# A change to a kernel

A Trainium2 kernel in raw Bass. Each change is traced through the code before it is run; then its result is given, and at the end why.

## The inputs

From the reference program:

~~~python
kernel_name = 'mk_xattn_ffn_d2_seqx_r8_2a8dde'
~~~

The reference program's inputs, by name, type and shape:

~~~text
x: float32 [2, 512, 128]
ctx_1024: float32 [2, 154, 128]
mask_BxS2_bk0: bool [2, 154]
L0_xattn_Wq: float32 [128, 128]
L0_xattn_bq: float32 [128]
L0_xattn_Wk: float32 [128, 128]
L0_xattn_bk: float32 [128]
L0_xattn_Wv: float32 [128, 128]
L0_xattn_bv: float32 [128]
L0_xattn_Wo: float32 [128, 128]
L0_xattn_bo: float32 [128]
L0_xattn_gamma: float32 [128]
L0_xattn_beta: float32 [128]
L0_ffn_wf: float32 [128, 128]
L0_ffn_uf: float32 [128, 128]
L0_ffn_bf: float32 [128]
L0_ffn_wi: float32 [128, 128]
L0_ffn_ui: float32 [128, 128]
L0_ffn_bi: float32 [128]
L0_ffn_wc: float32 [128, 128]
L0_ffn_uc: float32 [128, 128]
L0_ffn_bc: float32 [128]
L0_ffn_wo: float32 [128, 128]
L0_ffn_uo: float32 [128, 128]
L0_ffn_bo: float32 [128]
L0_ffn_in_c: float32 [128]
L1_xattn_Wq: float32 [128, 128]
L1_xattn_bq: float32 [128]
L1_xattn_Wkv: float32 [128, 256]
L1_xattn_bkv: float32 [256]
L1_xattn_Wo: float32 [128, 128]
L1_xattn_bo: float32 [128]
L1_ffn_Wg: float32 [128, 8]
L1_ffn_bg: float32 [8]
L1_ffn_W1: float32 [8, 128, 256]
L1_ffn_b1: float32 [8, 256]
L1_ffn_W2: float32 [8, 256, 128]
L1_ffn_b2: float32 [8, 128]
~~~

## The kernel

This version passes the check below. Parts that the changes do not touch are left out, as marked.

~~~python
from contextlib import ExitStack
import concourse.bass as bass
from concourse import mybir
P = 128
NB = 2
NJ = 4
T = NJ * P
TK = 154
KB = 32
TKP = P + KB
KR = TK - P
H = 16
HD = P // H
HG = 4
HQ = H // HG
GW = 32
HALVES = ((0, 9), (9, 7))
E = 8
HC = 2
BP = 64
EPS_LN = 1e-5
EPS_DEN = 1e-6
MASKED = -3e38
QK_SCALE = float(HD) ** -0.5
SLOTS = ((0, 0), (0, 1), (1, 0), (1, 1), (0, 2), (2, 0))
ROW_MASK = len(SLOTS) * HD
ROW_MAX = ROW_MASK + 1
ROWS_SCORE = ROW_MASK + 1
ROWS_ALL = ROW_MAX + 3
F32 = mybir.dt.float32
F32R = mybir.dt.float32r
BF16 = mybir.dt.bfloat16
U8 = mybir.dt.uint8
U32 = mybir.dt.uint32
ALU = mybir.AluOpType
ACT = mybir.ActivationFunctionType
AX = mybir.AxisListType
W_CTX = ("k0", "v0", "v1", "k1")
W_FFN = ("wf", "wi", "wc", "uf", "ui", "uc", "wo", "uo")
C_BQ0, C_BF, C_BI, C_BC, C_INC, C_BOF, C_BK1, C_BQ1, C_B1 = 0, 1, 2, 3, 4, 5, 6, 7, 8
N_COLS = C_B1 + E * HC
R_BO0, R_GAMMA, R_BETA, R_BO1, R_BG = 0, P, 2 * P, 3 * P, 4 * P
R_BK0, R_BV0, R_BV1 = R_BG + E, R_BG + E + P, R_BG + E + 2 * P
N_ROWS = R_BV1 + P
LN_X, LN_R, LN_X1, LN_X2, LN_X3 = range(5)
N_LN = 5
NJ_DVE = 2
T_NORM0, T_NORM1, T_NORM2, T_NORM3, T_TURN, T_PROJ, T_IN, T_GATE, T_COMB = range(9)
TAIL_UNITS = {6: T_NORM0, 7: T_NORM1, 8: T_NORM2, 9: T_NORM3, 11: T_TURN, 13: T_PROJ, 16: T_IN, 18: T_GATE}
TAIL_PE = {0: (T_NORM0, T_NORM1), 1: (T_NORM2, T_NORM3), 2: (T_TURN,), 3: (T_PROJ,), 5: (T_IN,), 6: (T_GATE,),
           7: (T_COMB,)}
TAIL_ACT = {2: (T_PROJ,), 5: (T_IN,), 6: (T_GATE,), 7: (T_COMB,)}
TAIL_DVE = {0: (T_NORM0, T_NORM1), 1: (T_NORM2, T_NORM3), 3: (T_PROJ,), 4: (T_IN,), 6: (T_GATE,)}
TAIL_LN = 4
LN_X3_UNIT = 13
SPLIT = (("AP", "AP", "DP", "--", "AD"), ("AP", "--", "DP", "--", "AD"))
LAG = 4
def two_blocks(nc, x, ctxt, mask, w_ctx, w_l0, w_ffn, w_l1, cols, rows, w1, w2, b2, out):
    with ExitStack() as ctx:
        def sb(name, shape, dt=F32):
            return ctx.enter_context(nc.sbuf_tensor(name, shape, dt))
        bank = [ctx.enter_context(nc.psum_tensor(f"bank{i}", [P, 512], F32)) for i in range(8)]
        def sem(name):
            return ctx.enter_context(nc.semaphore(name))
        x_t = sb("x_t", [P, NB, NJ, P])
        ctx_t = sb("ctx_t", [P, NB, TKP])
        ctx_rep = sb("ctx_rep", [P, NB, HG, KB])
        mask_u = sb("mask_u", [1, NB, TKP], U8)
        mask_b = sb("mask_b", [1, NB, TKP], BF16)
        wc_s = sb("wc_s", [P, 4 * P])
        w0_s = sb("w0_s", [P, 2 * P])
        wf_s = sb("wf_s", [P, 8 * P])
        w3_s = sb("w3_s", [P, 2 * P + E])
        col = sb("col", [P, N_COLS])
        row = sb("row", [P, N_ROWS])
        w1_s = sb("w1_s", [P, E, HC * P])
        w2_s = w1_s[:].rearrange("p e (c d) -> p e c d", c=HC)
        w1_h = sb("w1_h", [P, E, HC * P], F32R)
        w1_l = sb("w1_l", [P, E, HC * P], F32R)
        w2_h = sb("w2_h", [P, E, HC, P], F32R)
        w2_l = sb("w2_l", [P, E, HC, P], F32R)
        b2_s = sb("b2_s", [3 * E, P])
        b2_r = sb("b2_r", [3 * E, P])
        b2_part = sb("b2_part", [3 * E, 3, P], BF16)
        pick_e = sb("pick_e", [3 * E, E, P], BF16)
        ident = sb("ident", [P, P])
        ident_b = sb("ident_b", [P, P], BF16)
        ones_b = sb("ones_b", [3, T], BF16)
        ones_f = sb("ones_f", [1, P])
        m_half = sb("m_half", [P, NJ])
        iota_u = sb("iota_u", [P, E], U32)
        iota_f = sb("iota_f", [P, E])
        bq0_1 = sb("bq0_1", [P, 1])
        bq0_neg = sb("bq0_neg", [P, 1])
        gate0 = sb("gate0", [P, 3])
        gate1 = sb("gate1", [P, 3])
        c0_half = sb("c0_half", [P, 1])
        eps_den = sb("eps_den", [P, 1])
        v_done = sb("v_done", [1, 1])
        o_done = sb("o_done", [1, 1])
        stats = sb("stats", [P, N_LN, NB, NJ, 6])
        mv = sb("mv", [P, N_LN, NB, NJ, 2])
        vare = sb("vare", [P, N_LN, NB, NJ])
        rstd = sb("rstd", [P, N_LN, NB, NJ])
        neg_mean = sb("neg_mean", [P, N_LN, NB, NJ])
        mean_rstd = sb("mean_rstd", [P, N_LN, NB, NJ])
        k0 = sb("k0", [P, NB, 2, P])
        k0_b = sb("k0_b", [P, NB, 2, P])
# ... lines 109 to 147 left out
        v1f = k0_e
        v_a = sb("v_a", [P, NB, HQ, HG, HG * GW], F32R)
        v_b = sb("v_b", [P, NB, HQ, HG * GW], F32R)
        nmax = sb("nmax", [P, NB, NJ, H])
        nm_r1 = sb("nm_r1", [P, NB, NJ, H])
        nm_part = [sb(f"nm_part{k}", [P, NB, NJ, 3, n], BF16) for k, (_, n) in enumerate(HALVES)]
        nm_f = [sb(f"nm_f{k}", [3 * n, T], BF16) for k, (_, n) in enumerate(HALVES)]
        NPR = NB * 3
        prob = g_act[:].rearrange("p s g t -> p (s g) t")
        prob_h, prob_l = hid_h, hid_l
        o_ev = ((q_m[:, 0], q_m[:, 1], q_e[:, 0], q_e[:, 1]), (a_f[:, 0], a_f[:, 1], cell[:, 0], cell[:, 1]))
        o_sum = r_t[:].rearrange("p b j d -> p b (j d)").rearrange("p b (q n d) -> p b q n d", q=HQ, d=HD)
        rsum = sb("rsum", [P, NB, HQ, NJ * HG])
        o_t = z_n
        o_f = z_f
# ... lines 163 to 183 left out
        NCB = 3
        comb_b = w1_s[:].rearrange("p e h -> p (e h)")[:, 0:NCB * T].rearrange("p (n t) -> p n t", t=T)
        NH = NPR
# ... lines 187 to 276 left out
        pv_mm = sem("pv_mm")
        o_ev_ready = sem("o_ev_ready")
        o_normed = sem("o_normed")
        o_summed = sem("o_summed")
        o_turned = sem("o_turned")
        o_ready = sem("o_ready")
        o_tr = sem("o_tr")
        o_f_ready = sem("o_f_ready")
        att1_mm = sem("att1_mm")
        x2_bo_ready = sem("x2_bo_ready")
        x3_ready = sem("x3_ready")
        w_hi = sem("w_hi")
        w_lo = sem("w_lo")
        e_ready = sem("e_ready")
        e_tr = sem("e_tr")
        e_f_ready = sem("e_f_ready")
        e_h_ready = sem("e_h_ready")
        e_l_ready = sem("e_l_ready")
        logit_mm = sem("logit_mm")
        gap_ready = sem("gap_ready")
        gap_exp = sem("gap_exp")
        comb_ready = sem("comb_ready")
        comb_tr = sem("comb_tr")
        comb_f_ready = sem("comb_f_ready")
        comb_b_mm = sem("comb_b_mm")
        comb_b_ready = sem("comb_b_ready")
        h1_mm = sem("h1_mm")
        hid_full = sem("hid_full")
        weighted = sem("weighted")
        hid_hi = [sem(f"hid_hi{c}") for c in range(HC)]
        hid_lo_pool = sem("hid_lo_pool")
        hid_lo_dve = sem("hid_lo_dve")
        y_mm = sem("y_mm")
        y_f_ready = sem("y_f_ready")
        y_tr = sem("y_tr")
        res_ready = sem("res_ready")
        stored = sem("stored")
        UPB = H + HQ
        UNITS = [(hq, i) for hq in range(HQ) for i in range(HG + 1)]
        UNITS_ALL = NB * UPB
        RING = (0, 1, 6, 7)
        PV = (4, 5)
        TB = (2, 3)
        XP = ((4, 5), (2, 3))
        GROUPS = [(b, k, j, g, min(3, h0 + n - g)) for b in range(NB) for k, (h0, n) in enumerate(HALVES)
                  for j in range(NJ) for g in range(h0, h0 + n, 3)]
        END = [[sum(v[:2] <= (b, k) for v in GROUPS) for k in range(2)] for b in range(NB)]
        ITEMS = []
        for n in range(END[0][0], len(GROUPS)):
            ITEMS.append(n)
            for b in range(NB):
                for k in range(2):
                    if n + 1 == END[b][k] + 2:
                        ITEMS.append((b, k))
        ITEMS.append((1, 1))
        ALONE = 7
        PER_UNIT = {u: 2 if u % 3 == 2 else 1 for u in range(UNITS_ALL)}
        def items_after(u):
            lo = ALONE + sum(PER_UNIT[v] for v in range(u)) if u >= 0 else 0
            return range(lo, min(len(ITEMS), lo + (PER_UNIT[u] if u >= 0 else ALONE)))
        def bank_of(n):
            return RING[n % 4] if n < END[0][0] else TB[ITEMS.index(n) % 2]
        def hi_by(u):
            return SPLIT[u // UPB][u % UPB % (HG + 1)][0]
        def lo_by(u):
            return SPLIT[u // UPB][u % UPB % (HG + 1)][1]
        def hi_counts(n):
            at = [hi_by(u) for u in range(n)]
            return at.count("A"), at.count("D")
        def p_lo_counts(n):
            at = [lo_by(u) for u in range(n)]
            return at.count("P"), at.count("D")
        def lo_on_pool(e, c):
            return c == 0 or e % 2 == 0
        def lo_counts(n):
            at = [lo_on_pool(v // HC % E, v % HC) for v in range(n)]
            return sum(at), n - sum(at)
        def wait_both(engine, sem_a, sem_b, counts):
            for s_, n in zip((sem_a, sem_b), counts):
                if n:
                    engine.wait_ge(s_, n)
        block = ctx.enter_context(nc.Block())
        @block.sync
        def _(sp):
            for b in range(NB):
                sp.dma_start(x_t[:, b], x[b].rearrange("(p j) d -> p j d", j=NJ)).then_inc(ld_x[b], 16)
            sp.dma_start(row[:], rows.partition_broadcast(P)).then_inc(ld_row, 16)
            sp.dma_start(w0_s[:], w_l0).then_inc(ld_w0, 16)
            sp.dma_start(wf_s[:], w_ffn).then_inc(ld_wf, 16)
            sp.dma_start(w3_s[:], w_l1).then_inc(ld_w3, 16)
            for p in range(3):
                sp.dma_start(b2_s[p * E:(p + 1) * E], b2).then_inc(ld_b2, 16)
            sp.dma_start(w1_s[:], w1.rearrange("e d h -> d e h")).then_inc(ld_w1, 16)
            sp.wait_ge(mask_ready, 1)
            for b in range(NB):
                sp.dma_start(q_stack[BP * b + ROW_MASK:BP * b + ROW_MASK + 1],
                             ones_b[0:1, :].rearrange("p (o t) -> p o t", o=1).broadcast_to([1, H, T]))\
                  .then_inc(q_stacked[b], 16)
                sp.dma_start(k_stack[BP * b + ROW_MAX:BP * b + ROW_MAX + 3],
                             ones_b[:, 0:TKP].rearrange("p (o t) -> p o t", o=1).broadcast_to([3, H, TKP]))\
                  .then_inc(k_stacked[b], 16)
            sp.wait_ge(k_parts, 1)
            for b in range(NB):
                for s, (_, kp) in enumerate(SLOTS):
                    sp.dma_start(k_stack[BP * b + HD * s:BP * b + HD * s + HD], k_part[:, b, kp])\
                      .then_inc(k_stacked[b], 16)
                sp.dma_start(k_stack[BP * b + ROW_MASK:BP * b + ROW_MASK + 1],
                             mask_b[0:1, b:b + 1, :].broadcast_to([1, H, TKP])).then_inc(k_stacked[b], 16)
            for b in range(NB):
                for part in range(3):
# ... lines 387 to 401 left out
        def _(pool):
            steps = [0]
            def link(ins):
                steps[0] += 1
                ins.then_inc(pool_step, 1)
                pool.wait_ge(pool_step, steps[0])
# ... lines 408 to 414 left out
            def rstd_of(n, b):
                k = n * NB + b
                pool.wait_ge(var_ready, k + 1)
                link(pool.tensor_tensor(rstd[:, n, b], vare[:, n, b], m_half[:], ALU.pow))
                pool.tensor_tensor(mean_rstd[:, n, b], neg_mean[:, n, b], rstd[:, n, b], ALU.mult)\
                    .then_inc(rstd_ready, 1)
            def weight_lo(k):
                pool.wait_ge(w_hi, k + 1)
                w, h, lo = (w1_s, w1_h, w1_l) if k < 4 else (w2_s, w2_h, w2_l)
                s = slice(2 * (k % 4), 2 * (k % 4) + 2)
                pool.tensor_tensor(lo[:, s], w[:, s], h[:, s].bitcast(F32), ALU.subtract).then_inc(w_lo, 1)
            def add_rows(dst, src, off, b, done):
                v = row[:, off:off + P].rearrange("p (o d) -> p o d", o=1).broadcast_to([P, NJ, P])
                pool.tensor_tensor(dst[:, b], src[:, b], v, ALU.add).then_inc(done, 1)
# ... lines 429 to 469 left out
            def rows_of(k):
                return ident[0:3 * E, k * E:(k + 1) * E].rearrange("p (e o) -> p e o", o=1)\
                    .broadcast_to([3 * E, E, P])
# ... lines 473 to 481 left out
            def hidden_lo(b, e):
                for c in range(HC):
                    if not lo_on_pool(e, c):
                        continue
                    g = (b * E + e) * HC + c
                    pool.wait_ge(hid_hi[c], b * E + e + 1)
                    if g >= NH:
                        pool.wait_ge(y_mm, (g - NH) // HC + 1)
                    pool.tensor_tensor(hid_l[:, g % NH], hid[:, g % NH], hid_h[:, g % NH].bitcast(F32),
                                       ALU.subtract).then_inc(hid_lo_pool, 1)
            for u in range(UNITS_ALL):
                if u == UPB + LN_X3_UNIT:
                    rstd_of(LN_X3, 0)
                if lo_by(u) != "P":
                    continue
                n_act, n_dve = hi_counts(u + 1)
                if hi_by(u) == "A":
                    pool.wait_ge(prob_hi_act, n_act)
                else:
                    pool.wait_ge(prob_hi_dve, n_dve)
                if u >= NPR:
# ... lines 503 to 512 left out
        def _(act):
# ... lines 514 to 517 left out
            def copy_out(src, dst, ready, n, done):
                act.wait_ge(ready, n)
                nc.scalar.activation(dst, src, ACT.Copy).then_inc(done, 1)
            def weight_hi(k):
                act.wait_ge(ld_w1 if k < 4 else ld_w2, 16)
                w, h = (w1_s, w1_h) if k < 4 else (w2_s, w2_h)
                s = slice(2 * (k % 4), 2 * (k % 4) + 2)
                nc.scalar.activation(h[:, s], w[:, s], ACT.Copy).then_inc(w_hi, 1)
            def values_out(b):
                act.wait_ge(v0_ready, b + 1)
                nc.scalar.activation(v1[:, b, 0], bank[b][:, 2 * P:3 * P], ACT.Copy)
                nc.scalar.activation(v1[:, b, 1], bank[2 + b][:, 2 * P:3 * P], ACT.Copy).then_inc(v1_ready, 1)
            def normalise(n, b, src, dst, ready, first=NJ_DVE):
                act.wait_ge(rstd_ready, n * NB + b + 1)
                for j in range(first, NJ):
                    last = nc.scalar.activation(dst[:, b, j], src(b, j), ACT.Identity,
                                                bias=mean_rstd[:, n, b, j:j + 1], scale=rstd[:, n, b, j:j + 1])
                last.then_inc(ready, 1)
            def key_exp(b):
                act.wait_ge(k0_neg, b + 1)
                nc.scalar.activation(k0_e[:, b], k0_m[:, b], ACT.Exp).then_inc(k0_exp, 1)
            def query_exp(b):
                act.wait_ge(q0_mm, b + 1)
                if b == 0:
                    act.wait_ge(bq0_ready, 1)
                nc.scalar.activation(q_m[:, b], bank[6 + b][:], ACT.Relu, bias=bq0_neg[:], scale=-1.0)\
                  .then_inc(q0_neg, 1)
                act.wait_ge(q0_neg, b + 1)
                nc.scalar.activation(q_e[:, b], q_m[:, b], ACT.Exp, scale=-1.0).then_inc(q0_exp, 1)
            def denominator(b):
                act.wait_ge(kv0_ready, b + 1)
                act.wait_ge(q0_ready, b + 1)
                nc.scalar.activation(den[:, b], q0[:, b], ACT.Identity, bias=eps_den[:],
                                     scale=kv0[:, b, P:P + 1]).then_inc(den_ready, 1)
# ... lines 552 to 581 left out
            for step in range(NB):
                bias = gate0 if step == 0 else gate1
                for g in range(3):
                    if step == 0 and g == 2:
                        copy_out(bank[7][:], z_f[:, 1], z_tr, 2, z_f_ready)
                    act.wait_ge(gates_mm, 3 * step + g + 1)
                    nc.scalar.activation(g_act[:, step, g], bank[3 * step + g][:], ACT.Tanh,
                                         bias=bias[:, g:g + 1], scale=1.0 if g == 2 else 0.5).then_inc(gates_act, 1)
            for b in range(NB):
                act.wait_ge(h_mm, b + 1)
# ... lines 592 to 598 left out
            def max_out(b, k):
                n = 3 * HALVES[k][1]
                if b == 1:
                    act.wait_ge(nm_stacked[0][k], 16)
                src = bank[TB[ITEMS.index((b, k)) % 2]]
                copy_out(src[0:n, 0:T // 2].bitcast(BF16), nm_f[k][:], nm_tr, 2 * b + k + 1, nm_f_ready)
            def exps(u):
                act.wait_ge(st_mm, u + 1)
                if u >= NPR:
                    if hi_by(u - NPR) == "-":
                        act.wait_ge(pv_mm, u - NPR + 1)
                    else:
                        wait_both(act, prob_lo_pool, prob_lo_dve, p_lo_counts(u - NPR + 1))
                nc.scalar.activation(prob[:, u % NPR], bank[RING[u % 4]][:], ACT.Exp).then_inc(prob_ready, 1)
            def prob_hi(u):
                if hi_by(u) == "A":
                    act.wait_ge(prob_ready, u + 1)
                    if u >= NPR:
                        act.wait_ge(pv_mm, u - NPR + 1)
                    nc.scalar.activation(prob_h[:, u % NPR], prob[:, u % NPR], ACT.Copy).then_inc(prob_hi_act, 1)
            def group_out(m):
                b, hq = divmod(m, HQ)
                act.wait_ge(pv_mm, b * UPB + (hq + 1) * (HG + 1))
                nc.scalar.activation(o_ev[b][hq], bank[PV[m % 2]][:], ACT.Copy).then_inc(o_ev_ready, 1)
            def tail(b, piece):
                first = bank[TB[0]][:]
                if piece == T_PROJ:
                    copy_out(first, o_f[:, b], o_tr, b + 1, o_f_ready)
                elif piece == T_IN:
                    copy_out(first, e_h[:, b], e_tr, b + 1, e_h_ready)
                    nc.scalar.activation(e_f[:, b], first, ACT.Copy).then_inc(e_f_ready, 1)
                elif piece == T_GATE:
                    act.wait_ge(gap_ready, b + 1)
                    nc.scalar.activation(gap_e[:, b], gap[:, b], ACT.Exp).then_inc(gap_exp, 1)
                elif piece == T_COMB:
                    copy_out(bank[TB[0]][0:3 * E, 0:T // 2].bitcast(BF16), comb_f[:, b], comb_tr, b + 1,
                             comb_f_ready)
            def spread_comb(n):
                b = n // E
                act.wait_ge(comb_b_mm, n + 1)
                if n >= NCB:
                    act.wait_ge(weighted, (n - NCB + 1) * HC)
                nc.scalar.activation(comb_b[:, n % NCB], bank[XP[b][1]][:], ACT.Copy).then_inc(comb_b_ready, 1)
            def hidden(n):
                b, e = divmod(n, E)
                for c in range(HC):
                    g = n * HC + c
                    act.wait_ge(h1_mm, g + 1)
                    if g >= NH:
                        act.wait_ge(y_mm, (g - NH) // HC + 1)
                        n_pool, n_dve = lo_counts(g - NH + 1)
                        act.wait_ge(hid_lo_pool, n_pool)
                        if n_dve:
                            act.wait_ge(hid_lo_dve, n_dve)
                    v = e * HC + c
                    nc.scalar.activation(hid[:, g % NH], bank[RING[g % 4]][:], ACT.Relu,
                                         bias=col[:, C_B1 + v:C_B1 + v + 1], scale=1.0).then_inc(hid_full, 1)
            def hidden_hi(n):
                g = n * HC + 1
                act.wait_ge(weighted, g + 1)
                nc.scalar.activation(hid_h[:, g % NH], hid[:, g % NH], ACT.Copy).then_inc(hid_hi[1], 1)
            act.wait_ge(q_stacked[1], 16 * (len(SLOTS) + 1))
            for u in range(-1, UNITS_ALL + LAG + 1):
                if 0 <= u < UNITS_ALL:
                    exps(u)
                if 0 <= u - 1 < UNITS_ALL:
                    prob_hi(u - 1)
                if u < UNITS_ALL:
                    for i in items_after(u):
                        if isinstance(ITEMS[i], tuple):
                            max_out(*ITEMS[i])
                m, late = divmod(u - LAG - 1, HG + 1)
                if late == HG and m >= 0:
                    group_out(m)
                if u - UPB in TAIL_UNITS:
                    tail(0, TAIL_UNITS[u - UPB])
            tail(0, T_COMB)
            for n in range(NB * E + 1):
                if n < NB * E:
                    spread_comb(n)
                    hidden(n)
                if n >= 1:
                    hidden_hi(n - 1)
                for k in TAIL_ACT.get(n, ()):
                    tail(1, k)
                if n == E + 2:
                    copy_out(bank[XP[0][0]][:], y_f[:, 0], y_mm, E, y_f_ready)
            copy_out(bank[XP[1][0]][:], y_f[:, 1], y_mm, NB * E, y_f_ready)
        @block.tensor
        def _(pe):
            def transposes(dst, src, done):
                for j in range(NJ):
                    last = pe.transpose(dst[:, j * P:(j + 1) * P], src[:, j], ident[:])
                last.then_inc(done, 1)
            pe.wait_ge(ld_ctx, 32)
            pe.wait_ge(pad_ready, 1)
            for b in range(NB):
                pe.matmul(bank[b][:, 0:3 * P], ctx_t[:, b, 0:P], wc_s[:, 0:3 * P], start=True, stop=True)\
                  .then_inc(ctx_a_mm, 1)
                if b == 0:
                    pe.wait_ge(ctx_rep_ready, 1)
                pe.matmul(bank[2 + b][:, 0:3 * P], ctx_rep[:, b], wc_s[:, 0:3 * P], start=True, stop=True)\
                  .then_inc(ctx_b_mm, 1)
            pe.wait_ge(consts_ready, 3)
            for b in range(NB):
                pe.wait_ge(a_ready, b + 1)
                pe.wait_ge(a_ready_act, b + 1)
                transposes(bank[6 + b], a_n[:, b], a_tr)
                pe.wait_ge(ld_w0, 16)
                pe.wait_ge(a_f_ready, b + 1)
                pe.matmul(bank[6 + b][:], w0_s[:, 0:P], a_f[:, b], start=True, stop=True).then_inc(q0_mm, 1)
                pe.wait_ge(k0_ready, b + 1)
                pe.wait_ge(v0_ready, b + 1)
                o = bank[4 + b][:, 0:P + 1]
                pe.matmul(o, k0[:, b, 0], v0[:, b, 0], start=True, stop=False)
                pe.matmul(o, k0[0:KR, b, 1], v0[0:KR, b, 1], start=False, stop=True).then_inc(kv0_mm, 1)
            def numerator(b):
                pe.wait_ge(kv0_ready, b + 1)
                pe.wait_ge(q0_ready, b + 1)
                pe.matmul(bank[6 + b][:], kv0[:, b, 0:P], q0[:, b], start=True, stop=True).then_inc(num_mm, 1)
                if b == 0:
                    pe.wait_ge(ones_ready, 1)
                    pe.wait_ge(ld_row, 16)
                for j in range(NJ):
                    o = bank[4 + b][:, j * P:(j + 1) * P]
                    pe.matmul(o, a_f[:, b, j * P:(j + 1) * P], ident[:], start=j == 0, stop=False,
                              skip_group_check=True)
                    pe.matmul(o, ones_f[:], row[0:1, R_BO0:R_BO0 + P], start=False, stop=False,
                              skip_group_check=True)
            def project(b):
                pe.wait_ge(u_ready, b + 1)
                for j in range(NJ):
                    last = pe.matmul(bank[4 + b][:, j * P:(j + 1) * P], u_f[:, b, j * P:(j + 1) * P],
                                     w0_s[:, P:2 * P], start=False, stop=True, skip_group_check=True)
                last.then_inc(att0_mm, 1)
# ... lines 734 to 786 left out
            def scores(n):
                b, _, j, h0, nh = GROUPS[n]
                for i in range(nh):
                    last = pe.matmul(bank[bank_of(n)][:, i * TK:(i + 1) * TK],
                                     q_stack[BP * b:BP * b + ROWS_SCORE, h0 + i, j * P:(j + 1) * P],
                                     k_stack[BP * b:BP * b + ROWS_SCORE, h0 + i, 0:TK], start=True, stop=True)
                last.then_inc(score_mm, 1)
            def max_turn(b, k):
                pe.wait_ge(nm_parts, 2 * b + k + 1)
                nm_ps = bank[TB[ITEMS.index((b, k)) % 2]][0:3 * HALVES[k][1], 0:T // 2].bitcast(BF16)
                for j in range(NJ):
                    last = pe.transpose(nm_ps[:, j * P:(j + 1) * P], nm_part[k][:, b, j], ident_b[:])
                last.then_inc(nm_tr, 1)
            def item(i):
                if i >= 2:
                    before = ITEMS[i - 2]
                    if isinstance(before, tuple):
                        pe.wait_ge(nm_f_ready, 2 * before[0] + before[1] + 1)
                    else:
                        pe.wait_ge(max_taken, before + 1)
                it = ITEMS[i]
                if isinstance(it, tuple):
                    max_turn(*it)
                else:
                    if it == END[0][1]:
                        pe.wait_ge(q_stacked[1], 16 * (len(SLOTS) + 1))
                        pe.wait_ge(k_stacked[1], 16 * (len(SLOTS) + 2))
                    scores(it)
            def st(u):
                b, n = divmod(u, UPB)
                hq, i = UNITS[n]
                pe.wait_ge(nm_stacked[b][0], 16)
                if hq * HG + (i if i < HG else HG - 1) >= HALVES[1][0]:
                    pe.wait_ge(nm_stacked[b][1], 16)
                if u < 4:
                    pe.wait_ge(max_taken, END[0][0])
                else:
                    pe.wait_ge(prob_ready, u - 3)
                o = bank[RING[u % 4]]
                if i < HG:
                    last = pe.matmul(o[:], k_stack[BP * b:BP * b + ROWS_ALL, hq * HG + i, 0:P],
                                     q_stack[BP * b:BP * b + ROWS_ALL, hq * HG + i], start=True, stop=True)
                else:
                    for g in range(HG):
                        last = pe.matmul(o[KB * g:KB * g + KB], k_stack[BP * b:BP * b + ROWS_ALL, hq * HG + g, P:TKP],
                                         q_stack[BP * b:BP * b + ROWS_ALL, hq * HG + g], start=True, stop=True)
                last.then_inc(st_mm, 1)
            def pv(u):
                b, n = divmod(u, UPB)
                hq, i = UNITS[n]
                m = b * HQ + hq
                o = bank[PV[m % 2]]
                if u == 0:
                    pe.wait_ge(v_ready, 1)
                    pe.wait_ge(q_parts, 3 * NB)
                if i == 0 and m >= 2:
                    pe.wait_ge(o_ev_ready, m - 1)
                if hi_by(u) == "-":
                    pe.wait_ge(prob_ready, u + 1)
                    c = slice(GW * i, GW * i + GW)
                    last = pe.matmul(o[c], v_a[:, b, hq, i, c].bitcast(F32), prob[:, u % NPR], start=False, stop=False,
                                     skip_group_check=True)
                else:
                    wait_both(pe, prob_hi_act, prob_hi_dve, hi_counts(u + 1))
                    wait_both(pe, prob_lo_pool, prob_lo_dve, p_lo_counts(u + 1))
                    for part in (prob_h, prob_l):
                        last = pe.matmul(o[:], v_a[:, b, hq, i] if i < HG else v_b[:, b, hq], part[:, u % NPR],
                                         start=i == 0 and part is prob_h, stop=i == HG and part is prob_l,
                                         skip_group_check=True)
                last.then_inc(pv_mm, 1)
            def tail(b, piece):
                first, second = (bank[i] for i in TB)
                if piece <= T_NORM3:
                    hq = piece - T_NORM0
                    pe.wait_ge(o_ev_ready, b * HQ + hq + 1)
                    if b == 0 and hq == 0:
                        pe.wait_ge(max_taken, len(GROUPS))
                        pe.wait_ge(nm_f_ready, 2 * NB)
                    if hq >= 2:
                        pe.wait_ge(o_summed, b * HQ + hq - 1)
                    for j in range(NJ):
                        last = pe.transpose(bank[TB[hq % 2]][:, j * P:(j + 1) * P],
                                            o_ev[b][hq][:, j * P:(j + 1) * P], ident[:])
                    last.then_inc(o_turned, 1)
                elif piece == T_TURN:
                    pe.wait_ge(o_ready, b + 1)
                    transposes(first, o_t[:, b], o_tr)
                elif piece == T_PROJ:
                    pe.wait_ge(o_f_ready, b + 1)
                    for j in range(NJ):
                        last = pe.matmul(second[:, j * P:(j + 1) * P], o_f[:, b, j * P:(j + 1) * P],
                                         w3_s[:, P:2 * P], start=True, stop=True)
                    last.then_inc(att1_mm, 1)
                elif piece == T_IN:
                    pe.wait_ge(e_ready, b + 1)
                    transposes(first, e_n[:, b], e_tr)
                elif piece == T_GATE:
                    pe.wait_ge(e_f_ready, b + 1)
                    for j in range(NJ):
                        last = pe.matmul(second[:, j * E:(j + 1) * E], e_f[:, b, j * P:(j + 1) * P],
                                         w3_s[:, 2 * P:2 * P + E], start=True, stop=True)
                    last.then_inc(logit_mm, 1)
                elif piece == T_COMB:
                    pe.wait_ge(comb_ready, b + 1)
                    pe.wait_ge(e_l_ready, b + 1)
                    comb_ps = first[0:3 * E, 0:T // 2].bitcast(BF16)
                    for j in range(NJ):
                        last = pe.transpose(comb_ps[:, j * P:(j + 1) * P], comb_part[:, b, j], ident_b[:])
                    last.then_inc(comb_tr, 1)
            def comb_spread(n):
                b, e = divmod(n, E)
                if e == 0:
                    pe.wait_ge(comb_f_ready, b + 1)
                else:
                    pe.wait_ge(comb_b_ready, n)
                pe.matmul(bank[XP[b][1]][:], pick_e[:, e], comb_f[:, b], start=True, stop=True)\
                  .then_inc(comb_b_mm, 1)
            def up(n):
                b, e = divmod(n, E)
                if e == 0:
                    pe.wait_ge(e_l_ready, b + 1)
                for c in range(HC):
                    g = n * HC + c
                    if g == 0:
                        pe.wait_ge(prob_ready, UNITS_ALL)
                    if g >= 4:
                        pe.wait_ge(hid_full, g - 3)
                    o = bank[RING[g % 4]][:]
                    wh, wl = w1_h[:, e, c * P:(c + 1) * P], w1_l[:, e, c * P:(c + 1) * P]
                    pe.matmul(o, wh, e_h[:, b], start=True, stop=False)
                    pe.matmul(o, wh, e_l[:, b], start=False, stop=False)
                    pe.matmul(o, wl, e_h[:, b], start=False, stop=True).then_inc(h1_mm, 1)
            def down(n):
                b, e = divmod(n, E)
                y = bank[XP[b][0]][:]
                if e == 0:
                    pe.wait_ge(b2_ready, 1)
                    for k in range(3):
                        pe.matmul(y, b2_part[:, k], comb_f[:, b], start=k == 0, stop=False)
                for c in range(HC):
                    g = n * HC + c
                    pe.wait_ge(hid_hi[c], n + 1)
                    n_pool, n_dve = lo_counts(g + 1)
                    pe.wait_ge(hid_lo_pool, n_pool)
                    if n_dve:
                        pe.wait_ge(hid_lo_dve, n_dve)
                    hh, hl = hid_h[:, g % NH], hid_l[:, g % NH]
                    pe.matmul(y, w2_h[:, e, c], hh, start=False, stop=False)
                    pe.matmul(y, w2_l[:, e, c], hh, start=False, stop=False)
                    last = pe.matmul(y, w2_h[:, e, c], hl, start=False, stop=e == E - 1 and c == HC - 1)
                last.then_inc(y_mm, 1)
            def y_turn(b):
                pe.wait_ge(y_f_ready, b + 1)
                for j in range(NJ):
                    last = pe.transpose(bank[XP[b][1]][:, j * P:(j + 1) * P], y_f[:, b, j * P:(j + 1) * P], ident[:])
                last.then_inc(y_tr, 1)
            pe.wait_ge(q_stacked[0], 16 * (len(SLOTS) + 1))
            pe.wait_ge(k_stacked[0], 16 * (len(SLOTS) + 2))
            pe.wait_ge(x2_ready, NB)
            for n in range(END[0][0]):
                if n >= 4:
                    pe.wait_ge(max_taken, n - 3)
                scores(n)
            for u in range(-1, UNITS_ALL + LAG):
                if 0 <= u < UNITS_ALL:
                    st(u)
                if u >= LAG:
                    pv(u - LAG)
                if u < UNITS_ALL:
                    for i in items_after(u):
                        item(i)
                if u - UPB in TAIL_UNITS:
                    tail(0, TAIL_UNITS[u - UPB])
            tail(0, T_COMB)
            pe.wait_ge(w_lo, 8)
            comb_spread(0)
            for n in range(NB * E + 2):
                if n < NB * E:
                    up(n)
                for k in TAIL_PE.get(n, ()):
                    tail(1, k)
                if n >= 2:
                    down(n - 2)
                if n + 1 < NB * E:
                    comb_spread(n + 1)
                if n == E + 3:
                    y_turn(0)
            y_turn(1)
        @block.vector
        def _(dve):
            steps = [0]
            def link(ins):
                steps[0] += 1
                ins.then_inc(dve_step, 1)
                dve.wait_ge(dve_step, steps[0])
            def ln_stats(n, b, src):
                for j in range(NJ):
                    last = dve.bn_stats(stats[:, n, b, j], src[:, j])
                link(last)
                for j in range(NJ):
                    last = dve.bn_aggr(mv[:, n, b, j], stats[:, n, b, j])
                link(last)
                dve.tensor_scalar(neg_mean[:, n, b], mv[:, n, b, :, 0], -1.0, None, ALU.mult)
                dve.tensor_scalar(vare[:, n, b], mv[:, n, b, :, 1], EPS_LN, None, ALU.add).then_inc(var_ready, 1)
            def ln_apply(n, b, src, dst, tiles=NJ):
                dve.wait_ge(rstd_ready, n * NB + b + 1)
                for j in range(tiles):
                    last = dve.scalar_tensor_tensor(out=dst[:, b, j], in0=src[:, b, j], scalar=mv[:, n, b, j, 0:1],
                                                    in1=rstd[:, n, b, j:j + 1].broadcast_to([P, P]),
                                                    op0=ALU.subtract, op1=ALU.mult)
                return last
            def by_tile(ap):
                return ap.rearrange("p (j d) -> p j d", j=NJ)
            dve.memset(ctx_t[:, :, TK:TKP], 0.0).then_inc(pad_ready, 1)
            dve.memset(eps_den[:], EPS_DEN).then_inc(eps_ready, 1)
            dve.memset(v0[:, :, :, P:P + 1], 1.0)
            dve.memset(ones_b[:], 1.0)
            link(dve.memset(mask_b[:], MASKED))
            link(dve.memset(v_a[:].bitcast(F32), 0.0))
            dve.wait_ge(ld_x[0], 16)
            ln_stats(LN_X, 0, x_t[:, 0])
            dve.wait_ge(ld_ctx, 32)
            for g in range(HG):
                last = dve.tensor_copy(ctx_rep[:, :, g], ctx_t[:, :, P:TKP])
            last.then_inc(ctx_rep_ready, 1)
            dve.wait_ge(ld_x[1], 16)
            ln_stats(LN_X, 1, x_t[:, 1])
# ... lines 1014 to 1025 left out
            def keys_values(b):
                dve.wait_ge(ctx_a_mm, b + 1)
                dve.tensor_tensor(k0_b[:, b, 0], bank[b][:, 0:P], row[:, R_BK0:R_BK0 + P], ALU.add)
                dve.wait_ge(ctx_b_mm, b + 1)
                link(dve.tensor_tensor(k0_b[:, b, 1], bank[2 + b][:, 0:P], row[:, R_BK0:R_BK0 + P], ALU.add))
                dve.tensor_scalar(k0_m[:, b], k0_b[:, b], 0.0, None, ALU.min).then_inc(k0_neg, 1)
                dve.tensor_tensor(v0[:, b, 0, 0:P], bank[b][:, P:2 * P], row[:, R_BV0:R_BV0 + P], ALU.add)
                dve.tensor_tensor(v0[:, b, 1, 0:P], bank[2 + b][:, P:2 * P], row[:, R_BV0:R_BV0 + P],
                                  ALU.add).then_inc(v0_ready, 1)
            def keys_phi(b):
                dve.wait_ge(k0_exp, b + 1)
                dve.scalar_tensor_tensor(out=k0[:, b], in0=k0_b[:, b], scalar=1.0, in1=k0_e[:, b],
                                         op0=ALU.add, op1=ALU.max).then_inc(k0_ready, 1)
            def state(b):
                dve.wait_ge(kv0_mm, b + 1)
                dve.tensor_copy(kv0[:, b], bank[4 + b][:, 0:P + 1]).then_inc(kv0_ready, 1)
            def queries_phi(b):
                dve.wait_ge(q0_exp, b + 1)
                dve.scalar_tensor_tensor(out=q0[:, b], in0=bank[6 + b][:], scalar=bq0_1[:], in1=q_e[:, b],
                                         op0=ALU.add, op1=ALU.max).then_inc(q0_ready, 1)
            def reciprocal(b):
                dve.wait_ge(den_ready, b + 1)
                dve.reciprocal(rden[:, b], den[:, b]).then_inc(rden_ready, 1)
            def quotient(b):
                dve.wait_ge(rden_ready, b + 1)
                dve.wait_ge(num_mm, b + 1)
                dve.tensor_tensor(u_f[:, b], bank[6 + b][:], rden[:, b], ALU.mult).then_inc(u_ready, 1)
# ... lines 1053 to 1097 left out
            for step in range(NB):
                dve.wait_ge(gates_act, 3 * step + 1)
                if step == 0:
                    dve.tensor_scalar(g_f[:, 0], g_act[:, 0, 0], 1.0, c0_half[:], ALU.add, ALU.mult)
                else:
                    dve.scalar_tensor_tensor(out=g_f[:, 1], in0=g_act[:, 1, 0], scalar=1.0, in1=cell[:, 0],
                                             op0=ALU.add, op1=ALU.mult)
                dve.wait_ge(gates_act, 3 * step + 3)
                link(dve.scalar_tensor_tensor(out=g_i[:, step], in0=g_act[:, step, 1], scalar=1.0,
                                              in1=g_act[:, step, 2], op0=ALU.add, op1=ALU.mult))
                dve.scalar_tensor_tensor(out=cell[:, step], in0=g_i[:, step], scalar=0.5 if step == 0 else 1.0,
                                         in1=g_f[:, step], op0=ALU.mult, op1=ALU.add).then_inc(cell_ready, 1)
                dve.wait_ge(cell_ready, step + 1)
# ... lines 1111 to 1127 left out
            def maximum(n):
                b, k, j, h0, nh = GROUPS[n]
                dve.wait_ge(score_mm, n + 1)
                src = bank[bank_of(n)][:, 0:nh * TK]
                dve.tensor_reduce(nmax[:, b, j, h0:h0 + nh], src.rearrange("p (h k) -> p h k", k=TK),
                                  AX.X, ALU.max, negate=True).then_inc(max_taken, 1)
                if n + 1 == END[b][k]:
                    h0, nh = HALVES[k]
                    whole, rest, part = nmax[:, b, :, h0:h0 + nh], nm_r1[:, b, :, h0:h0 + nh], nm_part[k][:, b]
                    dve.wait_ge(max_taken, n + 1)
                    link(dve.tensor_copy(part[:, :, 0], whole))
                    link(dve.tensor_tensor(rest, whole, part[:, :, 0], ALU.subtract))
                    link(dve.tensor_copy(part[:, :, 1], rest))
                    dve.tensor_tensor(part[:, :, 2], rest, part[:, :, 1], ALU.subtract).then_inc(nm_parts, 1)
            def prob_hi(u):
                if hi_by(u) == "D":
                    dve.wait_ge(prob_ready, u + 1)
                    if u >= NPR:
                        dve.wait_ge(pv_mm, u - NPR + 1)
                    dve.tensor_copy(prob_h[:, u % NPR], prob[:, u % NPR]).then_inc(prob_hi_dve, 1)
            def prob_lo(u):
                if lo_by(u) == "D":
                    n_act, n_dve = hi_counts(u + 1)
                    if hi_by(u) == "A":
                        dve.wait_ge(prob_hi_act, n_act)
                    else:
                        dve.wait_ge(prob_hi_dve, n_dve)
                    if u >= NPR:
                        dve.wait_ge(pv_mm, u - NPR + 1)
                    dve.tensor_tensor(prob_l[:, u % NPR], prob[:, u % NPR], prob_h[:, u % NPR].bitcast(F32),
                                      ALU.subtract).then_inc(prob_lo_dve, 1)
            def tail(b, piece):
                first, second = (bank[i] for i in TB)
                if piece <= T_NORM3:
                    hq = piece - T_NORM0
                    dve.wait_ge(o_turned, b * HQ + hq + 1)
                    view = bank[TB[hq % 2]][:].rearrange("p (n c) -> p n c", c=GW)
                    dve.tensor_copy(o_sum[:, b, hq], view[:, :, HD + 1:2 * HD + 1])
                    link(dve.reciprocal(rsum[:, b, hq], view[:, :, HD]))
                    dve.tensor_tensor(o_sum[:, b, hq], view[:, :, 0:HD], o_sum[:, b, hq], ALU.add)\
                       .then_inc(o_summed, 1)
                    dve.wait_ge(o_summed, b * HQ + hq + 1)
                    f = slice(hq * HG * HD, (hq + 1) * HG * HD)
                    dve.tensor_tensor(o_t[:, b, :, f].rearrange("p j (g d) -> p j g d", d=HD),
                                      o_sum[:, b, hq].rearrange("p (j g) d -> p j g d", j=NJ),
                                      rsum[:, b, hq].rearrange("p (j g o) -> p j g o", j=NJ, o=1)
                                      .broadcast_to([P, NJ, HG, HD]), ALU.mult).then_inc(o_normed, 1)
                    if piece == T_NORM3:
                        dve.wait_ge(o_normed, (b + 1) * HQ)
                        dve.memset(o_done[:], 0.0).then_inc(o_ready, 1)
                elif piece == T_PROJ:
                    dve.wait_ge(att1_mm, b + 1)
                    dve.wait_ge(x2_bo_ready, b + 1)
                    dve.tensor_tensor(x3[:, b], by_tile(second[:]), x2_bo[:, b], ALU.add).then_inc(x3_ready, 1)
                    dve.wait_ge(x3_ready, b + 1)
                    ln_stats(LN_X3, b, x3[:, b])
                elif piece == T_IN:
                    ln_apply(LN_X3, b, x3, e_n).then_inc(e_ready, 1)
                elif piece == T_GATE:
                    dve.wait_ge(e_f_ready, b + 1)
                    dve.tensor_tensor(e_l[:, b], first[:], e_h[:, b].bitcast(F32), ALU.subtract)\
# ... lines 1189 to 1199 left out
                        last = dve.max_index(top_i[:, b, j], top_v[:, b, j], logit[:, b, j])
                    link(last)
                    link(dve.tensor_copy(top_f[:, b], top_i[:, b]))
                    iota = iota_f[:].rearrange("p (o e) -> p o e", o=1).broadcast_to([P, NJ, E])
                    def pick(k):
                        return top_f[:, b, :, k:k + 1].broadcast_to([P, NJ, E])
                    def weight(k):
                        return w_top[:, b, k].rearrange("p (j o) -> p j o", o=1).broadcast_to([P, NJ, E])
                    dve.tensor_tensor(hit1[:, b], iota, pick(0), ALU.is_equal)
                    dve.tensor_tensor(hit2[:, b], iota, pick(1), ALU.is_equal)
                    dve.wait_ge(gap_exp, b + 1)
                    link(dve.tensor_scalar(gap_1[:, b], gap_e[:, b], 1.0, None, ALU.add))
                    link(dve.reciprocal(w_top[:, b, 0], gap_1[:, b]))
                    link(dve.tensor_tensor(w_top[:, b, 1], w_top[:, b, 0], gap_e[:, b], ALU.mult))
                    dve.tensor_tensor(hit1w[:, b], hit1[:, b], weight(0), ALU.mult)
                    link(dve.tensor_tensor(hit2w[:, b], hit2[:, b], weight(1), ALU.mult))
                    link(dve.tensor_tensor(comb[:, b], hit1w[:, b], hit2w[:, b], ALU.add))
                    link(dve.tensor_copy(comb_part[:, b, :, 0], comb[:, b]))
                    link(dve.tensor_tensor(comb_r[:, b], comb[:, b], comb_part[:, b, :, 0], ALU.subtract))
                    link(dve.tensor_copy(comb_part[:, b, :, 1], comb_r[:, b]))
                    dve.tensor_tensor(comb_part[:, b, :, 2], comb_r[:, b], comb_part[:, b, :, 1],
                                      ALU.subtract).then_inc(comb_ready, 1)
            def hidden(n):
                for c in range(HC):
                    g = n * HC + c
                    h = hid[:, g % NH]
                    dve.wait_ge(hid_full, g + 1)
                    dve.wait_ge(comb_b_ready, n + 1)
                    dve.tensor_tensor(h, h, comb_b[:, n % NCB], ALU.mult).then_inc(weighted, 1)
                    if c == 0:
                        dve.wait_ge(weighted, g + 1)
                        dve.tensor_copy(hid_h[:, g % NH], h).then_inc(hid_hi[0], 1)
            def hidden_lo(n):
                if not lo_on_pool(n % E, 1):
                    g = n * HC + 1
                    dve.wait_ge(hid_hi[1], n + 1)
                    dve.tensor_tensor(hid_l[:, g % NH], hid[:, g % NH], hid_h[:, g % NH].bitcast(F32),
                                      ALU.subtract).then_inc(hid_lo_dve, 1)
            def finish(b):
                dve.wait_ge(y_tr, b + 1)
                dve.tensor_tensor(res[:, b], by_tile(bank[XP[b][1]][:]), x3[:, b], ALU.add).then_inc(res_ready, 1)
            dve.tensor_copy(iota_f[:], iota_u[:])
            for n in range(END[0][0]):
                maximum(n)
            for u in range(-1, UNITS_ALL + 1):
                if 0 <= u < UNITS_ALL:
                    prob_hi(u)
                if u >= 1:
                    prob_lo(u - 1)
                if u < UNITS_ALL:
                    for i in items_after(u):
                        if not isinstance(ITEMS[i], tuple):
                            maximum(ITEMS[i])
                if u - UPB in TAIL_UNITS:
                    tail(0, TAIL_UNITS[u - UPB])
            for n in range(NB * E + 1):
                if n < NB * E:
                    hidden(n)
                if n >= 1:
                    hidden_lo(n - 1)
                for k in TAIL_DVE.get(n, ()):
                    tail(1, k)
                if n == E + 3:
                    finish(0)
            finish(1)
def kernel(**inputs):
    import numpy as np
    import concourse.bacc as bacc
    from concourse.bass_utils import run_bass_kernel_spmd
    a = {k: np.asarray(v) for k, v in inputs.items()}
    def by_feature(m):
        return m.reshape(m.shape[:-1] + (H, HD)).swapaxes(-1, -2).reshape(m.shape)
    wk1, wv1 = a["L1_xattn_Wkv"][:, :P], a["L1_xattn_Wkv"][:, P:]
    bk1, bv1 = a["L1_xattn_bkv"][:P], a["L1_xattn_bkv"][P:]
    b1 = a["L1_ffn_b1"].reshape(E * HC, P)
    laid = {
        "x": a["x"],
        "ctxt": a["ctx_1024"].transpose(2, 0, 1),
        "mask": a["mask_BxS2_bk0"][None],
        "w_ctx": np.concatenate([a["L0_xattn_Wk"].T, a["L0_xattn_Wv"].T, wv1, by_feature(wk1)], axis=1),
        "w_l0": np.concatenate([a["L0_xattn_Wq"].T, a["L0_xattn_Wo"].T], axis=1),
        "w_ffn": np.concatenate([a["L0_ffn_" + n].T for n in W_FFN], axis=1),
        "w_l1": np.concatenate([by_feature(a["L1_xattn_Wq"]), a["L1_xattn_Wo"], a["L1_ffn_Wg"]], axis=1),
        "cols": np.stack([a["L0_xattn_bq"], a["L0_ffn_bf"], a["L0_ffn_bi"], a["L0_ffn_bc"], a["L0_ffn_in_c"],
                          a["L0_ffn_bo"], by_feature(bk1), by_feature(a["L1_xattn_bq"]), *b1], axis=1),
        "rows": np.concatenate([a["L0_xattn_bo"], a["L0_xattn_gamma"], a["L0_xattn_beta"], a["L1_xattn_bo"],
                                a["L1_ffn_bg"], a["L0_xattn_bk"], a["L0_xattn_bv"], bv1]),
        "w1": a["L1_ffn_W1"],
        "w2": a["L1_ffn_W2"],
        "b2": a["L1_ffn_b2"],
    }
    nc = bacc.Bacc("TRN2", target_bir_lowering=False, num_devices=1)
    arrays, args = {}, []
    for name, v in laid.items():
        v = np.ascontiguousarray(v)
        arrays[f"in_{name}"] = v
        args.append(nc.dram_tensor(f"in_{name}", v.shape, mybir.dt.from_np(v.dtype), kind="ExternalInput").ap())
    args.append(nc.dram_tensor("out_x", (NB, T, P), F32, kind="ExternalOutput").ap())
    two_blocks(nc, *args)
    r = run_bass_kernel_spmd(nc, [arrays], core_ids=[0])
    return r.results[0]["out_x"]
~~~

## The check

Each version is built for the chip and then run in the instruction-level simulator with its race detector on. The run must end, and the outputs must be finite and agree with the reference within bounds. A version can fail by a data race, a semaphore race, a deadlock, NaN or inf, wrong values, a read of memory that it has not written, or a refusal by the build. The simulator fills memory that was never written with NaN and refuses most reads of bytes that still belong to an earlier tile.

## Change 1, to the kernel above

~~~diff
--- before.py
+++ after.py
@@ -46,13 +46,15 @@
 N_LN = 5
 NJ_DVE = 2
 T_NORM0, T_NORM1, T_NORM2, T_NORM3, T_TURN, T_PROJ, T_IN, T_GATE, T_COMB = range(9)
-TAIL_UNITS = {6: T_NORM0, 7: T_NORM1, 8: T_NORM2, 9: T_NORM3, 11: T_TURN, 13: T_PROJ, 16: T_IN, 18: T_GATE}
+UNIT_PE = {1: T_NORM0, 2: T_NORM1, 3: T_NORM2, 4: T_NORM3, 6: T_TURN, 8: T_PROJ, 12: T_IN, 14: T_GATE, 18: T_COMB}
+UNIT_ACT = {7: T_PROJ, 12: T_IN, 14: T_GATE, 19: T_COMB}
+UNIT_DVE = {1: T_NORM0, 2: T_NORM1, 3: T_NORM2, 4: T_NORM3, 8: T_PROJ, 11: T_IN, 14: T_GATE}
 TAIL_PE = {0: (T_NORM0, T_NORM1), 1: (T_NORM2, T_NORM3), 2: (T_TURN,), 3: (T_PROJ,), 5: (T_IN,), 6: (T_GATE,),
            7: (T_COMB,)}
 TAIL_ACT = {2: (T_PROJ,), 5: (T_IN,), 6: (T_GATE,), 7: (T_COMB,)}
 TAIL_DVE = {0: (T_NORM0, T_NORM1), 1: (T_NORM2, T_NORM3), 3: (T_PROJ,), 4: (T_IN,), 6: (T_GATE,)}
 TAIL_LN = 4
-LN_X3_UNIT = 13
+LN_X3_UNIT = 10
 SPLIT = (("AP", "AP", "DP", "--", "AD"), ("AP", "--", "DP", "--", "AD"))
 LAG = 4
 def two_blocks(nc, x, ctxt, mask, w_ctx, w_l0, w_ffn, w_l1, cols, rows, w1, w2, b2, out):
@@ -330,7 +332,7 @@
                         ITEMS.append((b, k))
         ITEMS.append((1, 1))
         ALONE = 7
-        PER_UNIT = {u: 2 if u % 3 == 2 else 1 for u in range(UNITS_ALL)}
+        PER_UNIT = {u: 1 if u % 3 == 2 else 2 for u in range(UNITS_ALL)}
         def items_after(u):
             lo = ALONE + sum(PER_UNIT[v] for v in range(u)) if u >= 0 else 0
             return range(lo, min(len(ITEMS), lo + (PER_UNIT[u] if u >= 0 else ALONE)))
@@ -670,9 +672,8 @@
                 m, late = divmod(u - LAG - 1, HG + 1)
                 if late == HG and m >= 0:
                     group_out(m)
-                if u - UPB in TAIL_UNITS:
-                    tail(0, TAIL_UNITS[u - UPB])
-            tail(0, T_COMB)
+                if u - UPB in UNIT_ACT:
+                    tail(0, UNIT_ACT[u - UPB])
             for n in range(NB * E + 1):
                 if n < NB * E:
                     spread_comb(n)
@@ -955,9 +956,8 @@
                 if u < UNITS_ALL:
                     for i in items_after(u):
                         item(i)
-                if u - UPB in TAIL_UNITS:
-                    tail(0, TAIL_UNITS[u - UPB])
-            tail(0, T_COMB)
+                if u - UPB in UNIT_PE:
+                    tail(0, UNIT_PE[u - UPB])
             pe.wait_ge(w_lo, 8)
             comb_spread(0)
             for n in range(NB * E + 2):
@@ -1250,8 +1250,8 @@
                     for i in items_after(u):
                         if not isinstance(ITEMS[i], tuple):
                             maximum(ITEMS[i])
-                if u - UPB in TAIL_UNITS:
-                    tail(0, TAIL_UNITS[u - UPB])
+                if u - UPB in UNIT_DVE:
+                    tail(0, UNIT_DVE[u - UPB])
             for n in range(NB * E + 1):
                 if n < NB * E:
                     hidden(n)
~~~

### Trace

1. The diff, in order.
- Constants: `TAIL_UNITS` becomes `UNIT_PE`, `UNIT_ACT` and `UNIT_DVE`. Block 0's tail pieces move earlier, and `T_COMB` becomes a unit of its own (PE 18, ACT 19). PSUM banks 2 and 3 are touched.
- `LN_X3_UNIT` 13 to 10: Pool's `rstd_of(LN_X3, 0)` runs before unit 30.
- `PER_UNIT`: two items in most units, one where u % 3 == 2. Banks 2/3, `max_taken`, `nm_parts`, `nm_f_ready`.
- ACT loop: `UNIT_ACT` replaces `TAIL_UNITS`; `tail(0, T_COMB)` after the loop is removed. `comb_f`, `comb_f_ready`.
- PE loop: `UNIT_PE`; the trailing `tail(0, T_COMB)` is removed. `comb_tr`.
- DVE loop: `UNIT_DVE`.

2. Item counts. HQ = HG = 4, so UPB = 20 and UNITS_ALL = 40. Each block has 12 + 12 groups, so END = [[12, 24], [36, 48]]. ITEMS holds groups 12..47 and four turns: 40 entries, with (0,0) at 2, (0,1) at 15, (1,0) at 28 and (1,1) at 39. u = -1 takes 0..6, u = 0 takes 7 and 8, u = 1 takes 9 and 10, u = 2 takes 11, u = 4 takes 14 and 15, u = 12 takes 27 and 28, u = 18 takes 37 and 38, u = 19 takes 39. All 40 are issued by u = 19, so none is dropped.

3. Can the faster items deadlock? PE's `item(i)` waits on entry i - 2, at most two per unit, so that entry belongs to an earlier unit. DVE's `maximum` for u - 1 follows `prob_hi(u - 1)`, which needs only `exps(u - 1)`, fed by an earlier `st`. Turn (0,1) at u = 4 needs `nm_parts` 2 from `maximum(23)`, entry 12, u = 3. Turn (1,1) at u = 19 needs `maximum(47)`, entry 38, u = 18. `st(11)`, `st(20)` and `st(31)` need the turns of u = 4, 12 and 19. These progress.

4. Banks 2 and 3 at the first tail piece. PE `T_NORM0` runs at u = 21 and still has `pe.wait_ge(max_taken, len(GROUPS))` and `pe.wait_ge(nm_f_ready, 2 * NB)`. DVE reaches 48 at u = 18 and ACT's `max_out(1, 1)` is at u = 19. Both scoring readers are therefore done before the first transpose.

5. NORM pieces. `group_out(m)` runs at u = 5m + 9: 9, 14, 19, 24 for block 0. PE `T_NORM3` at u = 24 needs `o_ev_ready` 4, from ACT at u = 24, which needs `pv_mm` 20 from `pv(19)` at PE u = 23. Bank reuse is closed by `pe.wait_ge(o_summed, b * HQ + hq - 1)`. DVE's piece at u = 24 gives `o_ready`; PE's `T_TURN` is at u = 26.

6. PROJ to GATE. ACT copies `o_f` at u = 27, PE projects into bank 3 at u = 28, and DVE forms x3 and its statistics at u = 28. Pool waits `var_ready` 9 at u = 30, after its unit 27 work, and no unit from 30 onward is needed for DVE's u = 28 piece. DVE applies at u = 31, PE transposes and ACT copies at u = 32. At u = 34 ACT waits `gap_ready` and DVE waits `gap_exp`; DVE signals the first from PE's logits before waiting on the second. No cycle appears. The aliases of x3, e_n, e_h and comb_f are partly left out, so the verdict does not lean on them.

7. `T_COMB` itself. PE at u = 38 waits `comb_ready` and `e_l_ready`, so bank 2's DVE reader is done before it is rewritten. ACT at u = 39 waits `comb_tr` 1, writes `comb_f[:, 0]` and raises `comb_f_ready` to 1. Locally sound.

8. What did the removed trailing piece order? `comb_spread(0)` writes `bank[XP[b][1]]` with XP[0] = (4, 5), so bank 5, with `start=True`. Its only wait is `pe.wait_ge(comb_f_ready, b + 1)`. The PV banks are also (4, 5): `group_out(7)` reads `bank[PV[7 % 2]]` = bank 5. In ACT's loop it runs where divmod(u - 5, 5) = (7, 4), so u = 44, the last trip of `range(-1, UNITS_ALL + LAG + 1)`.

9. Before the change, ACT's `tail(0, T_COMB)` followed that loop, so its increment came from an instruction queued after `group_out(7)`. The Trainium skill's page on PSUM states that ScalarE's queue is strict FIFO, so `comb_f_ready` 1 covered the read of bank 5. Now the increment is at u = 39, five trips earlier, and says nothing about the read at u = 44.

10. Does another wait close it? On PE, u = 43 issues `pv(39)` into bank 5. Next come `pe.wait_ge(w_lo, 8)`, a weight count that does not involve `group_out`, and `comb_spread(0)`. The wait on `o_ev_ready` in `pv` occurs only at i == 0; for m = 7 it asks for 6, which is the release of m = 5. The next, in tail 1's `T_NORM0`, asks for 5 and comes after `comb_spread(0)`. The wait for 8 belongs to `T_NORM3` at n = 1, also later. Nothing holds the write until `group_out(7)` has read.

11. Conversely, `group_out(7)` waits only for `pv_mm` 40, from `pv(39)`, the matmul just before `comb_spread(0)` on the same queue. ACT starts reading 512 columns of bank 5 exactly as PE is free to overwrite them. The page on PSUM says a TensorE write and a ScalarE access to one bank and quadrant at once is a collision with wrong data. The two are unordered, so this is a race on every schedule.

12. Is bank 4 equally exposed? `down(0)` writes bank 4; `group_out(6)` is at ACT u = 39 and precedes `tail` within that trip. So `comb_f_ready` still covers that read, and only bank 5 is open.

13. Weighing: the item pacing, tail chain and Pool move hold on the printed lines. The unordered pair is PE's `comb_spread(0)` write and ACT's `group_out(7)` read of bank 5. No hang precedes it, and wrong values would only be its consequence. The forecast is that the race detector reports a data race there.

Verdict before the run: it fails with a data race (chance of passing: 4 in 100).

### Result

The version failed with a data race.

~~~text
PsumBankConflict: PSUM bank conflict (core 0): Activation READ(bank5) and the earlier PE WRITE(bank5) both use PSUM bank 5, partitions 0-31, and nothing orders them: the earlier instruction is PE instruction #400 and engine Activation is only synchronized with PE instructions through #399.
Prior Instruction I-1715 :  PE Matmult wait:S[comb_f_ready]>=1 out=[dt.float32@bank5_set:[[512, 128], [1, 512]]] in=[dt.bfloat16@k0_set:[[1024, 24], [1, 512]], dt.bfloat16@pick_e_set:[[1024, 24], [1, 128]]] start_tensor_calc=True stop_tensor_calc=True tile_size=(32, 128) tile_position=(0, 0)  update:S[comb_b_mm]++1
Current Instruction I-738 : ACT Activation wait:S[pv_mm]>=40 out=[dt.float32@y_t_set+512:[[1024, 128], [1, 512]]] in=[dt.float32@bank5_set:[[512, 128], [1, 512]], 0, 1, 0] func=ActivationFunctionType.Copy  update:S[o_ev_ready]++1
~~~

## Trying a fix

Steps 8 to 11 found it: PE instruction #400 is `comb_spread(0)` behind `comb_f_ready` 1, and the Activation read behind `pv_mm` 40 is `group_out(7)`, both on bank5. PE must wait for the eighth `o_ev_ready`; that keeps the early `T_COMB`.

~~~diff
--- before.py
+++ after.py
@@ -960,4 +960,5 @@
                     tail(0, UNIT_PE[u - UPB])
             pe.wait_ge(w_lo, 8)
+            pe.wait_ge(o_ev_ready, NB * HQ)
             comb_spread(0)
             for n in range(NB * E + 2):
~~~

`o_ev_ready` reaches NB * HQ = 8 only when `group_out(7)` has read bank 5, so the write now follows it. ACT gets there needing only `pv(39)`, already issued by PE, so no cycle forms. Banks 2 and 3 stay covered by `comb_ready` and `comb_f_ready`, the ring banks by `prob_ready` 40. The remaining risk is a second fault in the expert phase through a left-out alias; the printed waits there are unchanged, so a pass is likely. Chance of passing: 90 in 100.

The patched version passed the check.

The pass confirms that the wait for 8 orders the bank 5 write after the read and that no second fault stops the check; it was not run on a chip. It cures the fault and keeps the whole change. `up(0)`, queued behind the wait, gives up any overlap with that read. In the forecast, "needing only `pv(39)`" is false of ACT's queue: `T_COMB` ahead of it also needs `comb_tr` 1, issued earlier. The left-out aliases were flagged as a risk.

## Why change 1 failed

The rule that decides is on the Trainium skill's PSUM page: accesses by two engines to one bank and quadrant must be ordered, and a TensorE write at the same time as a ScalarE access there collides, with status 1004 and wrong data. Before the change, the place of `tail(0, T_COMB)` after ACT's loop gave that order. By the code, a write landing first destroys block 1's last group. The result on a chip would likely be wrong (inferred, not run).

The trace in hindsight. Steps 8 to 11 decided it, and the message shows their pair.

Step 3 is false in "which needs only `exps(u - 1)`": from u >= NPR = 6, `prob_hi(u)` also waits `pv_mm` for u - NPR + 1. That unit's `pv` is issued earlier, so no cycle follows. The same step's "so that entry belongs to an earlier unit" is false at u = -1, which takes seven items: entries 2 to 6 wait on entries 0 to 4 of the same trip. DVE's and ACT's own u = -1 trips release those, and they run no `prob_hi` or `exps`, so no cycle follows there either.

Step 6 rests on left-out lines where it says "DVE signals the first", since the `gap_ready` increment is not printed; the patched version's pass supports it. That pass also settles step 6's alias doubt, for the simulator only. It does not test step 12's claim that `comb_f_ready` covers bank 4, since the count of 8 covers `group_out(6)` as well; that claim rests on the printed order.

To carry over. When a stage that hands over a semaphore moves earlier on an in-order queue, list the reads and writes that its increment used to cover, here the last PV bank evacuation. Check that the next conflicting access on another engine is still ordered after them by some other wait, direct or through a chain.
